# Redistribution of the pair-kernel pieces over the opening of the first chunk in the DLRM tower

A Trainium2 kernel in raw Bass, reviewed for correctness before it was run.

## The reference

~~~python
import numpy as np
import jax
import jax.numpy as jnp
def _softmax(x, axis=-1):
    return jax.nn.softmax(x, axis=axis)
def _gelu(x):
    return jax.nn.gelu(x, approximate=True)
def _silu(x):
    return jax.nn.silu(x)
def _sigmoid(x):
    return jax.nn.sigmoid(x)
def _layernorm(x, axis=-1, eps=1e-05):
    m = jnp.mean(x, axis=axis, keepdims=True)
    v = jnp.var(x, axis=axis, keepdims=True)
    return (x - m) / jnp.sqrt(v + eps)
def _scatter_add(tgt, idx, src, axis=0):
    return tgt.at[idx].add(src)
def _segment_sum(src, seg, n):
    return jax.ops.segment_sum(src, seg, n)
kernel_name = 'mk_dlrm_tower_d1_rec_r8_ef8a60'
def setup_inputs(seed: int=0):
    np.random.seed(seed)
    _w = jnp.asarray
    def _rec_inputs():
        import jax
        import jax.numpy as jnp
        _tk = jax.random.key(seed)
        dense_ctx = jax.random.normal(jax.random.fold_in(_tk, 190), (2048, 16), jnp.float32)
        ids = jnp.stack([jax.random.randint(jax.random.fold_in(_tk, 200 + f), (2048,), 0, v, jnp.int32) for f, v in enumerate([125000, 12500, 12500, 1250, 1250, 125000, 12500, 12500, 1000, 125000, 12500, 12500, 1000, 1000, 1250, 12500, 1000, 12500, 1250, 1000, 1000, 1250, 1000, 1250, 1000, 1250, 1000, 1000, 1000, 1250, 1250, 1000])], axis=1)
        tbl_0 = 0.05 * jax.random.normal(jax.random.fold_in(_tk, 500 + 0), (125000, 64), jnp.float32)
        tbl_1 = 0.05 * jax.random.normal(jax.random.fold_in(_tk, 500 + 1), (12500, 64), jnp.float32)
        tbl_2 = 0.05 * jax.random.normal(jax.random.fold_in(_tk, 500 + 2), (12500, 64), jnp.float32)
        tbl_3 = 0.05 * jax.random.normal(jax.random.fold_in(_tk, 500 + 3), (1250, 64), jnp.float32)
        tbl_4 = 0.05 * jax.random.normal(jax.random.fold_in(_tk, 500 + 4), (1250, 64), jnp.float32)
        tbl_5 = 0.05 * jax.random.normal(jax.random.fold_in(_tk, 500 + 5), (125000, 64), jnp.float32)
        tbl_6 = 0.05 * jax.random.normal(jax.random.fold_in(_tk, 500 + 6), (12500, 64), jnp.float32)
        tbl_7 = 0.05 * jax.random.normal(jax.random.fold_in(_tk, 500 + 7), (12500, 64), jnp.float32)
        tbl_8 = 0.05 * jax.random.normal(jax.random.fold_in(_tk, 500 + 8), (1000, 64), jnp.float32)
        tbl_9 = 0.05 * jax.random.normal(jax.random.fold_in(_tk, 500 + 9), (125000, 64), jnp.float32)
        tbl_10 = 0.05 * jax.random.normal(jax.random.fold_in(_tk, 500 + 10), (12500, 64), jnp.float32)
        tbl_11 = 0.05 * jax.random.normal(jax.random.fold_in(_tk, 500 + 11), (12500, 64), jnp.float32)
        tbl_12 = 0.05 * jax.random.normal(jax.random.fold_in(_tk, 500 + 12), (1000, 64), jnp.float32)
        tbl_13 = 0.05 * jax.random.normal(jax.random.fold_in(_tk, 500 + 13), (1000, 64), jnp.float32)
        tbl_14 = 0.05 * jax.random.normal(jax.random.fold_in(_tk, 500 + 14), (1250, 64), jnp.float32)
        tbl_15 = 0.05 * jax.random.normal(jax.random.fold_in(_tk, 500 + 15), (12500, 64), jnp.float32)
        tbl_16 = 0.05 * jax.random.normal(jax.random.fold_in(_tk, 500 + 16), (1000, 64), jnp.float32)
        tbl_17 = 0.05 * jax.random.normal(jax.random.fold_in(_tk, 500 + 17), (12500, 64), jnp.float32)
        tbl_18 = 0.05 * jax.random.normal(jax.random.fold_in(_tk, 500 + 18), (1250, 64), jnp.float32)
        tbl_19 = 0.05 * jax.random.normal(jax.random.fold_in(_tk, 500 + 19), (1000, 64), jnp.float32)
        tbl_20 = 0.05 * jax.random.normal(jax.random.fold_in(_tk, 500 + 20), (1000, 64), jnp.float32)
        tbl_21 = 0.05 * jax.random.normal(jax.random.fold_in(_tk, 500 + 21), (1250, 64), jnp.float32)
        tbl_22 = 0.05 * jax.random.normal(jax.random.fold_in(_tk, 500 + 22), (1000, 64), jnp.float32)
        tbl_23 = 0.05 * jax.random.normal(jax.random.fold_in(_tk, 500 + 23), (1250, 64), jnp.float32)
        tbl_24 = 0.05 * jax.random.normal(jax.random.fold_in(_tk, 500 + 24), (1000, 64), jnp.float32)
        tbl_25 = 0.05 * jax.random.normal(jax.random.fold_in(_tk, 500 + 25), (1250, 64), jnp.float32)
        tbl_26 = 0.05 * jax.random.normal(jax.random.fold_in(_tk, 500 + 26), (1000, 64), jnp.float32)
        tbl_27 = 0.05 * jax.random.normal(jax.random.fold_in(_tk, 500 + 27), (1000, 64), jnp.float32)
        tbl_28 = 0.05 * jax.random.normal(jax.random.fold_in(_tk, 500 + 28), (1000, 64), jnp.float32)
        tbl_29 = 0.05 * jax.random.normal(jax.random.fold_in(_tk, 500 + 29), (1250, 64), jnp.float32)
        tbl_30 = 0.05 * jax.random.normal(jax.random.fold_in(_tk, 500 + 30), (1250, 64), jnp.float32)
        tbl_31 = 0.05 * jax.random.normal(jax.random.fold_in(_tk, 500 + 31), (1000, 64), jnp.float32)
        _rk = jax.random.fold_in(_tk, 7)
        W_top1 = 0.0441942 * jax.random.normal(jax.random.fold_in(_tk, 801), (512, 512), jnp.float32)
        W_top2 = 0.0441942 * jax.random.normal(jax.random.fold_in(_tk, 802), (512, 256), jnp.float32)
        W_top3 = 0.0625 * jax.random.normal(jax.random.fold_in(_tk, 803), (256, 1), jnp.float32)
        b_top1 = jnp.zeros((512,), jnp.float32)
        b_top2 = jnp.zeros((256,), jnp.float32)
        return (dense_ctx, ids, tbl_0, tbl_1, tbl_2, tbl_3, tbl_4, tbl_5, tbl_6, tbl_7, tbl_8, tbl_9, tbl_10, tbl_11, tbl_12, tbl_13, tbl_14, tbl_15, tbl_16, tbl_17, tbl_18, tbl_19, tbl_20, tbl_21, tbl_22, tbl_23, tbl_24, tbl_25, tbl_26, tbl_27, tbl_28, tbl_29, tbl_30, tbl_31, W_top1, b_top1, W_top2, b_top2, W_top3)
    dense_ctx, ids, tbl_0, tbl_1, tbl_2, tbl_3, tbl_4, tbl_5, tbl_6, tbl_7, tbl_8, tbl_9, tbl_10, tbl_11, tbl_12, tbl_13, tbl_14, tbl_15, tbl_16, tbl_17, tbl_18, tbl_19, tbl_20, tbl_21, tbl_22, tbl_23, tbl_24, tbl_25, tbl_26, tbl_27, tbl_28, tbl_29, tbl_30, tbl_31, W_top1, b_top1, W_top2, b_top2, W_top3 = _rec_inputs()
    def _L0_rec_setup():
        import jax, jax.numpy as jnp
        import numpy as np
        B, F, E = (512, 32, 64)
        P = F * (F - 1) // 2
        key = jax.random.key(seed)
        k1, k2 = jax.random.split(key)
        x = jax.random.normal(k1, (B, F, E), dtype=jnp.float32)
        kernel = jax.random.normal(k2, (E, P, E), dtype=jnp.float32) * 0.05
        return {'x': x, 'kernel': kernel}
    _L0_rec_all = _L0_rec_setup()
    _L0_rec_in = {k: v for k, v in _L0_rec_all.items() if k in ('kernel',)}
    del _L0_rec_all
    return {'dense_ctx': dense_ctx, 'ids': ids, 'tbl_0': tbl_0, 'tbl_1': tbl_1, 'tbl_2': tbl_2, 'tbl_3': tbl_3, 'tbl_4': tbl_4, 'tbl_5': tbl_5, 'tbl_6': tbl_6, 'tbl_7': tbl_7, 'tbl_8': tbl_8, 'tbl_9': tbl_9, 'tbl_10': tbl_10, 'tbl_11': tbl_11, 'tbl_12': tbl_12, 'tbl_13': tbl_13, 'tbl_14': tbl_14, 'tbl_15': tbl_15, 'tbl_16': tbl_16, 'tbl_17': tbl_17, 'tbl_18': tbl_18, 'tbl_19': tbl_19, 'tbl_20': tbl_20, 'tbl_21': tbl_21, 'tbl_22': tbl_22, 'tbl_23': tbl_23, 'tbl_24': tbl_24, 'tbl_25': tbl_25, 'tbl_26': tbl_26, 'tbl_27': tbl_27, 'tbl_28': tbl_28, 'tbl_29': tbl_29, 'tbl_30': tbl_30, 'tbl_31': tbl_31, 'W_top1': W_top1, 'b_top1': b_top1, 'W_top2': W_top2, 'b_top2': b_top2, 'W_top3': W_top3, 'L0_rec_kernel': _L0_rec_in['kernel']}
def reference(dense_ctx, ids, tbl_0, tbl_1, tbl_2, tbl_3, tbl_4, tbl_5, tbl_6, tbl_7, tbl_8, tbl_9, tbl_10, tbl_11, tbl_12, tbl_13, tbl_14, tbl_15, tbl_16, tbl_17, tbl_18, tbl_19, tbl_20, tbl_21, tbl_22, tbl_23, tbl_24, tbl_25, tbl_26, tbl_27, tbl_28, tbl_29, tbl_30, tbl_31, W_top1, b_top1, W_top2, b_top2, W_top3, L0_rec_kernel):
    import jax
    import jax.numpy as jnp
    def _L0_rec_ref(x, kernel):
        import jax, jax.numpy as jnp
        import numpy as np
        B, F, E = (512, 32, 64)
        P = F * (F - 1) // 2
        nf = x.shape[1]
        row_idx, col_idx = np.triu_indices(nf, k=1)
        p = x[:, row_idx, :]
        q = x[:, col_idx, :]
        kp = jnp.einsum('bpe,fpe,bpf->bp', p, kernel, q)
        return kp
    e = jnp.stack([tbl_0[ids[:, 0]], tbl_1[ids[:, 1]], tbl_2[ids[:, 2]], tbl_3[ids[:, 3]], tbl_4[ids[:, 4]], tbl_5[ids[:, 5]], tbl_6[ids[:, 6]], tbl_7[ids[:, 7]], tbl_8[ids[:, 8]], tbl_9[ids[:, 9]], tbl_10[ids[:, 10]], tbl_11[ids[:, 11]], tbl_12[ids[:, 12]], tbl_13[ids[:, 13]], tbl_14[ids[:, 14]], tbl_15[ids[:, 15]], tbl_16[ids[:, 16]], tbl_17[ids[:, 17]], tbl_18[ids[:, 18]], tbl_19[ids[:, 19]], tbl_20[ids[:, 20]], tbl_21[ids[:, 21]], tbl_22[ids[:, 22]], tbl_23[ids[:, 23]], tbl_24[ids[:, 24]], tbl_25[ids[:, 25]], tbl_26[ids[:, 26]], tbl_27[ids[:, 27]], tbl_28[ids[:, 28]], tbl_29[ids[:, 29]], tbl_30[ids[:, 30]], tbl_31[ids[:, 31]]], axis=1)
    z = _L0_rec_ref(e, L0_rec_kernel)
    z = z.reshape(z.shape[0], -1)
    h = jnp.concatenate([z, dense_ctx], axis=1)
    h = jnp.maximum(h @ W_top1 + b_top1, 0.0)
    h = jnp.maximum(h @ W_top2 + b_top2, 0.0)
    y = h @ W_top3
    return y
_drawn_inputs = setup_inputs
def setup_inputs(seed=0):
    import zlib
    import numpy as np
    out = dict(_drawn_inputs(seed))
    spreads = {'b_top1': (0.0, 0.1), 'b_top2': (0.0, 0.1)}
    factors = {'tbl_0': 6.413,
     'tbl_1': 5.931,
     'tbl_2': 5.79,
     'tbl_3': 5.841,
     'tbl_4': 4.74,
     'tbl_5': 6.029,
     'tbl_6': 5.631,
     'tbl_7': 5.011,
     'tbl_8': 5.646,
     'tbl_9': 5.807,
     'tbl_10': 5.564,
     'tbl_11': 5.427,
     'tbl_12': 5.258,
     'tbl_13': 5.173,
     'tbl_14': 5.735,
     'tbl_15': 5.652,
     'tbl_16': 5.334,
     'tbl_17': 5.952,
     'tbl_18': 5.013,
     'tbl_19': 5.405,
     'tbl_20': 5.226,
     'tbl_21': 5.622,
     'tbl_22': 5.976,
     'tbl_23': 5.897,
     'tbl_24': 5.938,
     'tbl_25': 5.478,
     'tbl_26': 5.614,
     'tbl_27': 5.534,
     'tbl_28': 5.855,
     'tbl_29': 5.589,
     'tbl_30': 5.66,
     'tbl_31': 6.04}
    for name, (base, spread) in spreads.items():
        noise = np.random.default_rng([zlib.crc32(name.encode()), seed]).standard_normal(out[name].shape)
        drawn = base * np.exp(spread * noise) if base else spread * noise
        out[name] = jnp.asarray(drawn.astype(out[name].dtype))
    for name, factor in factors.items():
        out[name] = (out[name] * factor).astype(out[name].dtype)
    return out
~~~

## The kernel before

This version passed the check below.

~~~python
from contextlib import ExitStack
import concourse.bass as bass
from concourse import mybir
F32 = mybir.dt.float32
F32R = mybir.dt.float32r
I32 = mybir.dt.int32
ALU = mybir.AluOpType
ACT = mybir.ActivationFunctionType
B, F, E = 2048, 32, 64
DENSE, H1, H2 = 16, 512, 256
P = 128
N = 512
CHUNKS = B // N
TILES = N // P
PAIRS = F // 2
AC_SLOT, AD_SLOT = PAIRS, PAIRS + 1
FOURS = F // 4
SLOTS = PAIRS + 2
def group_list():
    special = {m: [(4 * m + 1, AC_SLOT, m), (4 * m + 2, AD_SLOT, m)] for m in range(FOURS)}
    ac, ad = special[0]
    groups = [ac, ad, (3, 0, None), (2, 2, None), (2, 3, None), (3, 2, None), (3, 3, None)]
    ac, ad = special[1]
    groups += [(4, 0, None), (4, 4, None), (5, 0, None), (5, 4, None), ac]
    groups += [ad, (6, 0, None), (6, 4, None), (7, 0, None), (7, 2, None), (7, 4, None)]
    groups += [(j, k, None) for j in (8, 9) for k in (0, 1)]
    for j in range(10, F):
        if j % 4 == 2:
            groups += [(j, k, None) for k in range(2)] + special[j // 4]
            groups += [(j, k, None) for k in range(2, j // 2 - 1)]
        else:
            groups += [(j, k, None) for k in range(j // 2)]
    kept = [(F - 5, k, None) for k in range(PAIRS - 3 - KEPT, PAIRS - 3)]
    groups = [g for g in groups if g not in kept]
    groups.remove(special[FOURS - 1][0])
    at = groups.index((F - 2, 0, None))
    groups[at:at] = [special[FOURS - 1][0]] + kept
    soon = [(F - 1, k, None) for k in range(4)]
    groups = [g for g in groups if g not in soon]
    at = groups.index((F - 2, EARLY_LAST, None))
    return groups[:at] + soon + groups[at:]
KEPT = 8
EARLY_LAST = 5
def slot_of(group):
    return group[1]
def field_pairs(group):
    j, s, m = group
    if m is None:
        return (2 * s, j), (2 * s + 1, j)
    return (4 * m, j), (4 * m + (2 if s == AC_SLOT else 3), j)
GROUPS = group_list()
DUOS = len(GROUPS) // 2
QUADS = len(GROUPS) // 4
DUO = [sorted(GROUPS[2 * d:2 * d + 2], key=slot_of) for d in range(DUOS)]
Z_QUADS = P // 8
Z_BANKS = -(-QUADS // Z_QUADS)
SUM_ROWS = 2 * (QUADS - (Z_BANKS - 1) * Z_QUADS)
PIECE = 1024
PIECE_GROUPS = PIECE // (2 * E)
PIECES = len(GROUPS) // PIECE_GROUPS
STAGES, LATE_STAGES = 4, 2
EARLY = PIECES - STAGES
BORROWED_SLOT = PAIRS - LATE_STAGES * PIECE // N
ROW_RING = 4
HALF_RING = 4
def half_slots():
    slots = {}
    for j in range(1, F):
        if j % 4 >= 2 and j < F - 2:
            slots[j] = j % 4 - 2
        elif j < 20:
            slots[j] = 3 - j % 4
        else:
            slots[j] = 2 + j % 2
    return slots
HALF_SLOT = half_slots()
def predecessor(j):
    here = [i for i in range(1, j) if HALF_SLOT[i] == HALF_SLOT[j]]
    if here:
        return here[-1], 0
    return [i for i in range(1, F) if HALF_SLOT[i] == HALF_SLOT[j]][-1], 1
def stage_of(p):
    if p < EARLY:
        return p % STAGES, p // STAGES + 1
    return STAGES + (p - EARLY) % LATE_STAGES, (p - EARLY) // LATE_STAGES + 1
def duos_where(test):
    return [d for d in range(DUOS) if any(test(g) for g in DUO[d])]
FIRST_MOVING = {j: duos_where(lambda g: g[0] == j)[0] for j in range(1, F)}
LAST_MOVING = {j: duos_where(lambda g: g[0] == j)[-1] for j in range(1, F)}
LAST_READ = {s: duos_where(lambda g: g[1] == s or g[2] == s // 2)[-1] for s in range(PAIRS)}
SPECIAL_DUO = {m: duos_where(lambda g: g[2] == m)[-1] for m in range(FOURS)}
TOGETHER = 4
LENT = (4,)
STEPS = [(2, 3), (1,)] + [(2 * q, 2 * q + 1) for q in range(2, PAIRS)]
RANK = {j: r + 1 for r, j in enumerate(j for step in STEPS for j in step)}
FIRST_USE = {q: duos_where(lambda g: g[0] // 2 == q or (g[1] if g[2] is None else 2 * g[2] + 1) == q)[0]
             for q in range(PAIRS)}
FIRST_DUO = {q: min(FIRST_MOVING[2 * q], FIRST_MOVING[2 * q + 1]) for q in range(2, PAIRS)}
FIRST_DUO[PAIRS - 1] = FIRST_MOVING[F - 2]
def split_schedule():
    at = {}
    for q in range(2, PAIRS):
        free = max([0] + [LAST_MOVING[i] + 1 for i, last_chunk in map(predecessor, (2 * q, 2 * q + 1))
                          if not last_chunk])
        even = free + 1 + (free + 1) % 2
        first = FIRST_DUO[q]
        at[2 * q] = even if even < first else max(min(free, first), min(even, first - 1))
        at[2 * q + 1] = max(at[2 * q], min(at[2 * q] + 2, FIRST_MOVING[2 * q + 1] - 1))
        if q <= 5:
            for j in (2 * q, 2 * q + 1):
                at[j] = max(LAST_MOVING[predecessor(j)[0]] + 1, FIRST_DUO[q] - 3 + j % 2) if q > 2 else 1
    return at
SPLIT_BEFORE = split_schedule()
TURN_BEFORE = {q: FIRST_DUO[q - 3] if q > 5 else q - 4 for q in range(4, PAIRS)}
FIRST_TURN = {2: 1, 3: 2} | {q: FIRST_DUO[q - 2] + 1 if q in LENT else min(FIRST_USE[q] - 3, SPLIT_BEFORE[2 * q] - 2)
              for q in range(4, PAIRS)}
NEXT_LATE = {LAST_READ[0] + 3: 2, LAST_READ[0] + 4: 3}
FIRST_NEXT_TURN = {FIRST_TURN[PAIRS - 1] + 1: 0, FIRST_TURN[PAIRS - 1] + 2: 1, **NEXT_LATE}
NEXT_TURN = {FIRST_DUO[PAIRS - 3]: 0, FIRST_DUO[PAIRS - 2]: 1, **NEXT_LATE}
NEXT_SPLIT = {LAST_READ[0] + 4: 2, LAST_READ[0] + 6: 3, LAST_MOVING[F - 2] + 3: 1}
STARTING = [8, 14, 20, 20]
SECOND = 20
LAST_PIECES = BORROWED_SLOT - 1
PIECES_BY = {q: min(PIECES, SECOND - (SECOND - PIECES) * (q - 2) // (LAST_PIECES - 2)) for q in range(2, PAIRS)}
def piece_schedule():
    at = {p: min((p - STARTING[1]) // 4, 1) for p in range(STARTING[1], SECOND)}
    for q in range(3, PAIRS):
        start, end = SPLIT_BEFORE[2 * q - 1] + 2, SPLIT_BEFORE[2 * q + 1] + 2
        pieces = range(PIECES_BY[q - 1], PIECES_BY[q])
        for n, p in enumerate(pieces):
            at[p] = start + n * (end - start) // len(pieces)
    return at
PIECE_BEFORE = piece_schedule()
SPILL_BEFORE = {0: 5, 1: 7, 2: FOURS}
COPY_BEFORE = {kb: DUO[2 * (Z_QUADS * (kb + 1) + 1)][-1][0] // 2 + 2 for kb in range(Z_BANKS - 1)}
def z_rows():
    rows, dense = [], 0
    for kb in range(Z_BANKS):
        for r in range(P):
            column_tile, s, half = r // 32, r % 32 // 2, r % 2
            quad = kb * Z_QUADS + s
            if quad < QUADS:
                group = DUO[2 * quad + column_tile // 2][column_tile % 2]
                rows.append(field_pairs(group)[half])
            else:
                rows.append(dense)
                dense += 1
    return rows
def dlrm_tower(nc, ids, tables, pair_kernel, dense, w1, b1, w2, b2, w3, z_dram, out):
    with ExitStack() as ctx:
        def psum(name, shape):
            return ctx.enter_context(nc.psum_tensor(name, shape, F32))
        def sem(name):
            return ctx.enter_context(nc.semaphore(name))
        place = [-(-nc.sbuf_base // 32) * 32]
        def sb(name, shape, dt, at=place):
            width = 4
            for s in shape[1:]:
                width *= s
            t = nc.alloc_sbuf_tensor_at(name, shape, dt, offset=at[0])
            at[0] += -(-width // 32) * 32
            return t
        kernel_at = place[0]
        freed = [place[0]]
        kernel_sb = sb("kernel_sb", [P, len(GROUPS), 2 * E], F32R)
        staged = [nc.alloc_sbuf_tensor_at(f"staged{i}", [P, PIECE], F32, offset=kernel_at + (EARLY + i) * 4 * PIECE)
                  for i in range(STAGES)]
        multiplier = sb("multiplier", [P, SLOTS, N], F32)
        rows = sb("rows", [P, ROW_RING, TILES, 2, E], F32)
        halves = sb("halves", [P, HALF_RING, 2, N], F32R)
        products = sb("products", [P, 4, 2, N], F32)
        sums = sb("sums", [P, N], F32)
        idx = sb("idx", [P, TILES, F], I32)
        identity = sb("identity", [P, P], F32)
        selector = sb("selector", [P, 62], F32)
        w1_sb = sb("w1_sb", [P, 4, H1], F32, freed)
        w2_sb = sb("w2_sb", [P, 4, H2], F32, freed)
        w3_sb = sb("w3_sb", [P, 2, 32], F32, freed)
        b1_sb = sb("b1_sb", [P, 4], F32, freed)
        b2_sb = sb("b2_sb", [P, 2], F32, freed)
        z_sb = sb("z_sb", [P, CHUNKS, Z_BANKS, N], F32, freed)
        h1_sb = sb("h1_sb", [P, 2, 4, N], F32, freed)
        h2_sb = sb("h2_sb", [P, CHUNKS, 2, N], F32, freed)
        y_sb = sb("y_sb", [P, N], F32, freed)
        freed_duo = -(-(freed[0] - kernel_at) // (4 * 2 * E * 2))
        y_ps = [psum(f"y_ps{i}", [P, 2, N]) for i in range(2)]
        sum_ps = [psum(f"sum_ps{i}", [P, N]) for i in range(2)]
        turned = [psum(f"turned{i}", [P, N]) for i in range(2)]
        ids_landed = sem("ids_landed")
        rows_landed = [sem(f"rows_landed{i}") for i in range(ROW_RING)]
        pool_passed = sem("pool_passed")
        sync_passed = sem("sync_passed")
        identity_cleared = sem("identity_cleared")
        identity_made = sem("identity_made")
        selector_cleared = sem("selector_cleared")
        selector_made = sem("selector_made")
        kernel_landed = [sem(f"kernel_landed{i}") for i in range(STAGES + LATE_STAGES)]
        kernel_high = sem("kernel_high")
        kernel_split = sem("kernel_split")
        pair_turned = sem("pair_turned")
        pair_stored = sem("pair_stored")
        special_stored = sem("special_stored")
        field_high = sem("field_high")
        field_split = sem("field_split")
        field_ready = sem("field_ready")
        field_moved = sem("field_moved")
        duo_ready = sem("duo_ready")
        duo_multiplied = sem("duo_multiplied")
        quad_summed = sem("quad_summed")
        bank_copied = sem("bank_copied")
        bank_spilled = sem("bank_spilled")
        dense_placed = sem("dense_placed")
        weights_landed = sem("weights_landed")
        z_landed = [sem(f"z_landed{c}") for c in range(CHUNKS)]
        h1_ready = sem("h1_ready")
        h1_kept = sem("h1_kept")
        h2_ready = sem("h2_ready")
        h2_kept = sem("h2_kept")
        y_ready = sem("y_ready")
        y_kept = sem("y_kept")
        out_written = sem("out_written")
        SPILLED = (Z_BANKS - 1 + 4) * 16
        def loaded(p, lo, hi):
            stage = stage_of(p)[0]
            if stage < STAGES:
                return staged[stage][lo:hi, :]
            at = BORROWED_SLOT + (stage - STAGES) * PIECE // N
            return multiplier[lo:hi, at:at + PIECE // N, :].rearrange("p s n -> p (s n)")
        def kept(p, lo, hi):
            return kernel_sb[lo:hi, p * PIECE_GROUPS:(p + 1) * PIECE_GROUPS, :].rearrange("p g e -> p (g e)")
        block = ctx.enter_context(nc.Block())
        @block.gpsimd
        def _(pool):
            def make_identity():
                nc.gpsimd.memset(identity[:], 0.0).then_inc(identity_cleared, 1)
                pool.wait_ge(identity_cleared, 1)
                nc.gpsimd.affine_select(out=identity[:], in_=identity[:], compare_op=ALU.not_equal, fill=1.0, base=0,
                                        pattern=[[-1, P]], channel_multiplier=1).then_inc(identity_made, 1)
            def gather(c, first):
                if not first:
                    for s in range(ROW_RING):
                        pool.wait_ge(rows_landed[s], c * (PAIRS // ROW_RING) * 2 * TILES * 16)
                        pool.sem_inc(pool_passed, 1)
                src = ids[:, 0] if first else ids[:, bass.ds(c, 1)].rearrange("p o t f -> p (o t) f")
                pool.dma_start(idx[:], src).then_inc(ids_landed, 16)
                if first:
                    make_identity()
                pool.wait_ge(ids_landed, c * 16 + 16)
                pool.sem_inc(pool_passed, 1)
                for q in range(PAIRS):
                    if not first or q >= ROW_RING:
                        pool.wait_ge(pair_turned, c * PAIRS + (q - ROW_RING + 1))
                        pool.sem_inc(pool_passed, 1)
                    for h in range(2):
                        j = 2 * q + h
                        for t in range(TILES):
                            pool.indirect_dma_start(rows[:, q % ROW_RING, t, h, :], None, tables[j],
                                                    bass.IndirectOffsetOnAxis(ap=idx[:, t, j:j + 1], axis=0)
                                                    ).then_inc(rows_landed[q % ROW_RING], 16)
            gather(0, True)
            with pool.Fori(1, CHUNKS) as c:
                gather(c, False)
        @block.sync
        def _(sp):
            def load(p):
                stage, uses = stage_of(p)
                if uses > 1:
                    sp.wait_ge(kernel_split, p + 1 - (STAGES if p < EARLY else LATE_STAGES))
                for half in range(2):
                    sp.dma_start(loaded(p, half * E, half * E + E), pair_kernel[p]).then_inc(kernel_landed[stage], 16)
            def special(c, m, first):
                sp.wait_ge(pair_stored, c * PAIRS + 2 * m + 2)
                sp.sem_inc(sync_passed, 1)
                if m:
                    sp.wait_ge(duo_multiplied, c * DUOS + SPECIAL_DUO[m - 1] + 1)
                elif not first:
                    sp.wait_ge(duo_multiplied, (c - 1) * DUOS + SPECIAL_DUO[FOURS - 1] + 1)
                low, high = slice(0, E), slice(E, P)
                for slot, source in ((AC_SLOT, low), (AD_SLOT, high)):
                    sp.dma_start(multiplier[low, slot, :], multiplier[low, 2 * m, :]).then_inc(special_stored, 16)
                    sp.dma_start(multiplier[high, slot, :], multiplier[source, 2 * m + 1, :]).then_inc(special_stored, 16)
            def spill(c, kb):
                sp.wait_ge(bank_copied, c * Z_BANKS + kb + 1)
                if kb < Z_BANKS - 1:
                    sp.dma_start(z_dram[kb, :, bass.ds(c * N, N)], sums[:]).then_inc(bank_spilled, 16)
                else:
                    for q in range(4):
                        sp.dma_start(z_dram[kb, q * 32:q * 32 + SUM_ROWS, bass.ds(c * N, N)],
                                     sums[q * 32:q * 32 + SUM_ROWS, :]).then_inc(bank_spilled, 16)
            def chunk(c, first):
                loads = 0
                for m in range(FOURS):
                    if first:
                        for p in range(loads, PIECES_BY[2 * m + 1] if m else STARTING[1] + 2):
                            load(p)
                            loads = p + 1
                    for kb in range(Z_BANKS - 1):
                        if SPILL_BEFORE[kb] == m:
                            spill(c, kb)
                    special(c, m, first)
                    if m == 3 and not first:
                        spill(c - 1, Z_BANKS - 1)
                spill(c, Z_BANKS - 2)
            chunk(0, True)
            for q in range(4):
                sp.dma_start(z_dram[Z_BANKS - 1, q * 32 + SUM_ROWS:q * 32 + 32, :],
                             dense[q * 4:q * 4 + 4, :]).then_inc(dense_placed, 16)
            with sp.Fori(1, CHUNKS) as c:
                chunk(c, False)
            sp.wait_ge(duo_ready, (CHUNKS - 1) * DUOS + freed_duo)
            for dst, src in ((w1_sb, w1), (w2_sb, w2), (w3_sb, w3), (b1_sb, b1), (b2_sb, b2)):
                sp.dma_start(dst[:], src).then_inc(weights_landed, 16)
            sp.wait_ge(dense_placed, 4 * 16)
            for c in range(CHUNKS):
                if c == CHUNKS - 1:
                    spill(c, Z_BANKS - 1)
                sp.wait_ge(bank_spilled, (c + 1) * SPILLED)
                sp.dma_start(z_sb[:, c], z_dram[:, :, c * N:c * N + N].rearrange("k p n -> p k n")).then_inc(z_landed[c], 16)
            sp.wait_ge(y_kept, 1)
            sp.dma_start(out.rearrange("o (c n) -> (o c) n", n=N), y_sb[0:P:32, :]).then_inc(out_written, 16)
            sp.wait_ge(out_written, 16)
        @block.tensor
        def _(pe):
            def turn(c, q, first):
                pe.wait_ge(rows_landed[q % ROW_RING], (c * (PAIRS // ROW_RING) + q // ROW_RING + 1) * 2 * TILES * 16)
                if q >= 2 or not first:
                    pe.wait_ge(pair_stored, c * PAIRS + q - 1)
                for t in range(TILES):
                    last = nc.tensor.transpose(turned[q % 2][:, t * P:(t + 1) * P],
                                               rows[:, q % ROW_RING, t].rearrange("p h e -> p (h e)"), identity[:])
                last.then_inc(pair_turned, 1)
            def bilinear(c, d, first):
                if not first or d >= 2:
                    pe.wait_ge(duo_multiplied, c * DUOS + d - 1)
                for bank, group in enumerate(DUO[d]):
                    for half in range(2):
                        last = nc.tensor.matmul(y_ps[d % 2][:, bank, :], kernel_sb[:, GROUPS.index(group), :],
                                                halves[:, HALF_SLOT[group[0]], half, :],
                                                start=(half == 0), stop=(half == 1))
                last.then_inc(duo_ready, 1)
            def add_up(c, quad, first):
                pe.wait_ge(duo_multiplied, c * DUOS + 2 * quad + 2)
                kb, s = quad // Z_QUADS, quad % Z_QUADS
                if s == 0 and not (first and kb < 2):
                    pe.wait_ge(bank_copied, c * Z_BANKS + kb - 1)
                for q in range(4):
                    last = nc.tensor.matmul(sum_ps[kb % 2][32 * q:32 * q + 32, :], selector[:, 30 - 2 * s:62 - 2 * s],
                                            products[:, (2 * quad + q // 2) % 4, q % 2, :],
                                            start=(s == 0), stop=(s == Z_QUADS - 1 or quad == QUADS - 1))
                last.then_inc(quad_summed, 1)
            def chunk(c, first):
                if first:
                    pe.wait_ge(identity_made, 1)
                    turn(c, 0, first)
                    turn(c, 1, first)
                pieces, fields = 0, 0
                for d in range(DUOS):
                    if d in FIRST_NEXT_TURN and first:
                        turn(c + 1, FIRST_NEXT_TURN[d], False)
                    elif d in NEXT_TURN and not first:
                        with pe.If(c < CHUNKS - 1):
                            turn(c + 1, NEXT_TURN[d], False)
                    for q, before in (FIRST_TURN if first else TURN_BEFORE).items():
                        if before == d:
                            turn(c, q, first)
                    if max(RANK[g[0]] for g in DUO[d]) > fields:
                        fields = max(RANK[g[0]] for g in DUO[d])
                        pe.wait_ge(field_ready, c * (F - 1) + fields)
                    if first and d * 2 // PIECE_GROUPS + 1 > pieces:
                        pieces = d * 2 // PIECE_GROUPS + 1
                        pe.wait_ge(kernel_split, pieces)
                    bilinear(c, d, first)
                    if d % 2 and d > 2:
                        add_up(c, d // 2 - 1, first)
                    elif d == 0 and not first:
                        add_up(c - 1, QUADS - 1, False)
            chunk(0, True)
            with pe.Fori(1, CHUNKS) as c:
                chunk(c, False)
            add_up(CHUNKS - 1, QUADS - 1, False)
            def layer1(c):
                pe.wait_ge(z_landed[c], 16)
                for n in range(4):
                    if c:
                        pe.wait_ge(h1_kept, (c - 1) * 4 + n + 1)
                    else:
                        pe.wait_ge(duo_multiplied, CHUNKS * DUOS)
                    for kb in range(4):
                        last = nc.tensor.matmul(y_ps[n // 2][:, n % 2, :], w1_sb[:, kb, n * P:n * P + P],
                                                z_sb[:, c, kb, :], start=(kb == 0), stop=(kb == 3))
                    last.then_inc(h1_ready, 1)
            def layer2(c):
                pe.wait_ge(h1_kept, 4 * c + 4)
                for n in range(2):
                    if c:
                        pe.wait_ge(h2_kept, (c - 1) * 2 + n + 1)
                    else:
                        pe.wait_ge(bank_copied, CHUNKS * Z_BANKS)
                    for kb in range(4):
                        last = nc.tensor.matmul(sum_ps[n][:], w2_sb[:, kb, n * P:n * P + P], h1_sb[:, c % 2, kb, :],
                                                start=(kb == 0), stop=(kb == 3))
                    last.then_inc(h2_ready, 1)
            def layer3():
                pe.wait_ge(h2_kept, 2 * CHUNKS)
                for kb in range(2):
                    for c in range(CHUNKS):
                        last = nc.tensor.matmul(turned[0][32 * c:32 * c + 32, :], w3_sb[:, kb, :], h2_sb[:, c, kb, :],
                                                start=(kb == 0), stop=(kb == 1))
                last.then_inc(y_ready, 1)
            pe.wait_ge(weights_landed, 5 * 16)
            for step in range(CHUNKS + 1):
                if step < CHUNKS:
                    layer1(step)
                if step >= 1:
                    layer2(step - 1)
            layer3()
        @block.scalar
        def _(act):
            def kernel_piece_high(p):
                stage, uses = stage_of(p)
                act.wait_ge(kernel_landed[stage], uses * 32)
                if p >= EARLY:
                    act.wait_ge(kernel_split, EARLY)
                nc.scalar.activation(kept(p, 0, P), loaded(p, 0, P), ACT.Copy).then_inc(kernel_high, 1)
            def copy(dst, src):
                return nc.scalar.activation(dst, src, ACT.Copy)
            def half(h):
                return slice(h * E, h * E + E)
            def store(c, q, first):
                act.wait_ge(pair_turned, c * PAIRS + q + 1)
                if not first:
                    act.wait_ge(duo_multiplied, (c - 1) * DUOS + LAST_READ[q] + 1)
                elif q == BORROWED_SLOT:
                    act.wait_ge(kernel_split, PIECES)
                copy(multiplier[:, q, :], turned[q % 2][:]).then_inc(pair_stored, 1)
            def prepare(c, fields, first):
                own = {j: half(j % 2) for j in fields}
                other = {j: half(1 - j % 2) for j in fields}
                for j in fields:
                    before, last_chunk = predecessor(j)
                    if not last_chunk:
                        act.wait_ge(duo_ready, c * DUOS + LAST_MOVING[before] + 1)
                    elif not first:
                        act.wait_ge(duo_ready, (c - 1) * DUOS + LAST_MOVING[before] + 1)
                    act.wait_ge(pair_stored, c * PAIRS + j // 2 + 1)
                    copy(halves[own[j], HALF_SLOT[j], 0, :], multiplier[own[j], j // 2, :]).then_inc(field_high, 1)
                for j in fields:
                    act.wait_ge(field_high, c * (F - 1) + RANK[j])
                    copy(halves[other[j], HALF_SLOT[j], 0, :], halves[own[j], HALF_SLOT[j], 0, :].bitcast(F32))
                    act.wait_ge(field_split, c * (F - 1) + RANK[j])
                    copy(halves[other[j], HALF_SLOT[j], 1, :],
                         halves[own[j], HALF_SLOT[j], 1, :].bitcast(F32)).then_inc(field_ready, 1)
            def prepare_pair(c, q, first):
                (e, o), (low, high) = (HALF_SLOT[2 * q], HALF_SLOT[2 * q + 1]), (half(0), half(1))
                act.wait_ge(duo_ready, c * DUOS + LAST_MOVING[predecessor(2 * q)[0]] + 1)
                act.wait_ge(pair_stored, c * PAIRS + q + 1)
                copy(halves[:, e, 0, :], multiplier[:, q, :]).then_inc(field_high, 2)
                act.wait_ge(duo_ready, c * DUOS + LAST_MOVING[predecessor(2 * q + 1)[0]] + 1)
                act.wait_ge(field_high, c * (F - 1) + RANK[2 * q + 1])
                for n in range(2):
                    if n == 1:
                        act.wait_ge(field_split, c * (F - 1) + RANK[2 * q + 1])
                    copy(halves[high, o, n, :], halves[high, e, n, :].bitcast(F32))
                    copy(halves[low, o, n, :], halves[high, e, n, :].bitcast(F32)).then_inc(field_moved, 1)
                act.wait_ge(field_moved, (c * (PAIRS - TOGETHER) + q - TOGETHER + 1) * 2)
                for n in range(2):
                    last = copy(halves[high, e, n, :], halves[low, e, n, :].bitcast(F32))
                last.then_inc(field_ready, 2)
            def copy_bank(c, kb, first):
                act.wait_ge(quad_summed, c * QUADS + min(Z_QUADS * (kb + 1), QUADS))
                if not first or kb:
                    act.wait_ge(bank_spilled, c * SPILLED + kb * 16)
                nc.scalar.activation(sums[:], sum_ps[kb % 2][:], ACT.Copy).then_inc(bank_copied, 1)
            def chunk(c, first):
                def starting(q):
                    if first:
                        for p in range(STARTING[q - 1] if q else 0, STARTING[q]):
                            kernel_piece_high(p)
                    store(c, q, first)
                starting(0)
                starting(1)
                prepare(c, (2, 3), first)
                if first:
                    prepare(c, (1,), first)
                starting(2)
                starting(3)
                if not first:
                    prepare(c, (1,), first)
                if first:
                    for p in range(STARTING[-1], SECOND):
                        kernel_piece_high(p)
                for q in range(2, PAIRS):
                    for kb in range(Z_BANKS - 1):
                        if COPY_BEFORE[kb] == q:
                            copy_bank(c, kb, first)
                    if first and q + 1 in LENT:
                        store(c, q + 1, first)
                    if q < TOGETHER:
                        prepare(c, (2 * q, 2 * q + 1), first)
                    else:
                        prepare_pair(c, q, first)
                    if first and q + 1 < PAIRS:
                        for p in range(PIECES_BY[q], PIECES_BY[q + 1]):
                            kernel_piece_high(p)
                    if not first and q + 2 < PAIRS:
                        store(c, q + 2, first)
                    if first and 3 < q + 1 < PAIRS and q + 1 not in LENT:
                        store(c, q + 1, first)
                    if q == 4 and not first:
                        copy_bank(c - 1, Z_BANKS - 1, False)
                for kb in range(Z_BANKS - 1):
                    if COPY_BEFORE[kb] >= PAIRS:
                        copy_bank(c, kb, first)
            chunk(0, True)
            with act.Fori(1, CHUNKS) as c:
                chunk(c, False)
            copy_bank(CHUNKS - 1, Z_BANKS - 1, False)
            def keep1(c):
                if c >= 2:
                    act.wait_ge(h2_ready, 2 * (c - 1))
                for n in range(4):
                    act.wait_ge(h1_ready, 4 * c + n + 1)
                    nc.scalar.activation(h1_sb[:, c % 2, n, :], y_ps[n // 2][:, n % 2, :], ACT.Relu,
                                         bias=b1_sb[:, n:n + 1]).then_inc(h1_kept, 1)
            def keep2(c):
                for n in range(2):
                    act.wait_ge(h2_ready, 2 * c + n + 1)
                    nc.scalar.activation(h2_sb[:, c, n, :], sum_ps[n][:], ACT.Relu,
                                         bias=b2_sb[:, n:n + 1]).then_inc(h2_kept, 1)
            act.wait_ge(weights_landed, 5 * 16)
            for step in range(CHUNKS + 1):
                if step < CHUNKS:
                    keep1(step)
                if step >= 1:
                    keep2(step - 1)
        @block.vector
        def _(dve):
            nc.vector.memset(selector[:], 0.0).then_inc(selector_cleared, 1)
            dve.wait_ge(selector_cleared, 1)
            nc.vector.memset(selector[0:E, 30:31], 1.0).then_inc(selector_made, 1)
            nc.vector.memset(selector[E:P, 31:32], 1.0).then_inc(selector_made, 1)
            def kernel_piece_low(p):
                dve.wait_ge(kernel_high, p + 1)
                nc.vector.tensor_tensor(kept(p, E, P), loaded(p, E, P), kept(p, E, P).bitcast(F32),
                                        ALU.subtract).then_inc(kernel_split, 1)
            def split(c, j):
                if j // 2 >= TOGETHER:
                    dve.wait_ge(field_high, c * (F - 1) + RANK[j + 1])
                    at = slice(0, P)
                else:
                    dve.wait_ge(field_high, c * (F - 1) + RANK[j])
                    at = slice(j % 2 * E, j % 2 * E + E)
                nc.vector.tensor_tensor(halves[at, HALF_SLOT[j], 1, :], multiplier[at, j // 2, :],
                                        halves[at, HALF_SLOT[j], 0, :].bitcast(F32), ALU.subtract).then_inc(field_split, 2 if j // 2 >= TOGETHER else 1)
            def multiply(c, d, first):
                if not first or d >= 4:
                    dve.wait_ge(quad_summed, c * QUADS + d // 2 - 1)
                dve.wait_ge(duo_ready, c * DUOS + d + 1)
                s0, s1 = (slot_of(g) for g in DUO[d])
                if s0 == s1:
                    for bank in range(2):
                        last = nc.vector.tensor_tensor(products[:, d % 4, bank, :], y_ps[d % 2][:, bank, :],
                                                       multiplier[:, s0, :], ALU.mult)
                else:
                    last = nc.vector.tensor_tensor(products[:, d % 4], y_ps[d % 2][:],
                                                   multiplier[:, s0:s1 + 1:s1 - s0, :], ALU.mult)
                last.then_inc(duo_multiplied, 1)
            def chunk(c, first):
                if first:
                    for p in range(STARTING[1]):
                        kernel_piece_low(p)
                    for j in (2, 3, 1):
                        split(c, j)
                pairs, fours = 0, 0
                for d in range(DUOS):
                    if d in NEXT_SPLIT and first:
                        split(c + 1, NEXT_SPLIT[d])
                    elif d in NEXT_SPLIT:
                        with dve.If(c < CHUNKS - 1):
                            split(c + 1, NEXT_SPLIT[d])
                    for p in range(STARTING[1], PIECES):
                        if first and PIECE_BEFORE[p] == d:
                            kernel_piece_low(p)
                    for j in range(4, F):
                        if SPLIT_BEFORE[j] == d and (j < 2 * TOGETHER or j % 2 == 0):
                            split(c, j)
                    for _, s, m in DUO[d]:
                        if m is None and s + 1 > pairs:
                            pairs = s + 1
                            dve.wait_ge(pair_stored, c * PAIRS + pairs)
                        elif m is not None and m + 1 > fours:
                            fours = m + 1
                            dve.wait_ge(special_stored, (c * FOURS + fours) * 64)
                    multiply(c, d, first)
            chunk(0, True)
            with dve.Fori(1, CHUNKS) as c:
                chunk(c, False)
            dve.wait_ge(y_ready, 1)
            nc.vector.tensor_copy(y_sb[:], turned[0][:]).then_inc(y_kept, 1)
def kernel(**inputs):
    import numpy as np
    import concourse.bacc as bacc
    from concourse.bass_utils import run_bass_kernel_spmd
    pair_number = {}
    for i in range(F):
        for j in range(i + 1, F):
            pair_number[i, j] = len(pair_number)
    ids = np.ascontiguousarray(np.asarray(inputs["ids"]).reshape(CHUNKS, TILES, P, F).transpose(2, 0, 1, 3))
    by_pair = np.asarray(inputs["L0_rec_kernel"]).transpose(1, 0, 2)
    k = np.stack([by_pair[pair_number[i, j]] if i < j else by_pair[pair_number[j, i]].T
                  for g in GROUPS for i, j in field_pairs(g)], axis=1).reshape(E, PIECES, PIECE)
    pair_kernel = np.ascontiguousarray(k.transpose(1, 0, 2))
    pairs = len(pair_number)
    w1_rows = [pair_number[min(r), max(r)] if isinstance(r, tuple) else pairs + r for r in z_rows()]
    w1 = np.ascontiguousarray(np.asarray(inputs["W_top1"])[w1_rows].reshape(4, P, H1).transpose(1, 0, 2))
    w2 = np.ascontiguousarray(np.asarray(inputs["W_top2"]).reshape(4, P, H2).transpose(1, 0, 2))
    w3 = np.ascontiguousarray(np.broadcast_to(np.asarray(inputs["W_top3"]).reshape(2, P).T[:, :, None], (P, 2, 32)))
    b1 = np.ascontiguousarray(np.asarray(inputs["b_top1"]).reshape(4, P).T)
    b2 = np.ascontiguousarray(np.asarray(inputs["b_top2"]).reshape(2, P).T)
    dense = np.ascontiguousarray(np.asarray(inputs["dense_ctx"]).T)
    arrays = {"ids": ids, "pair_kernel": pair_kernel, "dense": dense, "w1": w1, "b1": b1, "w2": w2, "b2": b2, "w3": w3}
    for f in range(F):
        arrays[f"tbl_{f}"] = np.ascontiguousarray(inputs[f"tbl_{f}"])
    nc = bacc.Bacc("TRN2", target_bir_lowering=False, num_devices=1)
    ap = {n: nc.dram_tensor(n + "_dram", a.shape, mybir.dt.from_np(a.dtype), kind="ExternalInput").ap()
          for n, a in arrays.items()}
    z_dram = nc.dram_tensor("z_dram", (Z_BANKS, P, B), F32, kind="Internal").ap()
    out = nc.dram_tensor("out_dram", (1, B), F32, kind="ExternalOutput").ap()
    dlrm_tower(nc, ap["ids"], [ap[f"tbl_{f}"] for f in range(F)], ap["pair_kernel"], ap["dense"], ap["w1"], ap["b1"],
               ap["w2"], ap["b2"], ap["w3"], z_dram, out)
    r = run_bass_kernel_spmd(nc, [{n + "_dram": a for n, a in arrays.items()}], core_ids=[0])
    return r.results[0]["out_dram"].reshape(B, 1)
~~~

## The change

In the first chunk the scalar engine interleaves two jobs: rounding the staged pair-kernel pieces, and copying the first transposed field pairs out of PSUM. The new `STARTING` list puts fewer pieces ahead of each of the first four pair stores, so those pairs, and the fields prepared from them, become available sooner. One piece of the opening twenty now follows the fourth store. The vector engine's subtraction schedule and the sync engine's load split both derive from the same list and move with it.

~~~diff
--- before.py
+++ after.py
@@ -117,9 +117,9 @@
 NEXT_LATE = {LAST_READ[0] + 3: 2, LAST_READ[0] + 4: 3}
 FIRST_NEXT_TURN = {FIRST_TURN[PAIRS - 1] + 1: 0, FIRST_TURN[PAIRS - 1] + 2: 1, **NEXT_LATE}
 NEXT_TURN = {FIRST_DUO[PAIRS - 3]: 0, FIRST_DUO[PAIRS - 2]: 1, **NEXT_LATE}
 NEXT_SPLIT = {LAST_READ[0] + 4: 2, LAST_READ[0] + 6: 3, LAST_MOVING[F - 2] + 3: 1}
-STARTING = [8, 14, 20, 20]
+STARTING = [7, 12, 17, 19]
 SECOND = 20
 LAST_PIECES = BORROWED_SLOT - 1
 PIECES_BY = {q: min(PIECES, SECOND - (SECOND - PIECES) * (q - 2) // (LAST_PIECES - 2)) for q in range(2, PAIRS)}
 def piece_schedule():
~~~

## The check

The check is the build for the chip, then a run in the instruction-level simulator with its race detector on. The run must end, and the outputs must be finite and agree with the reference within bounds. The ways it can end:

A. it passes
B. a data race: two accesses to the same memory (SBUF, PSUM or DRAM) that nothing orders, a PSUM bank conflict among them
C. a semaphore race: a wait that different increments can meet, or an increment or clear that is not ordered with a wait and can change what the wait sees
D. deadlock or hang: instructions wait on each other for ever, whether the build finds the cycle, the simulator stops, or the run times out
E. NaN or inf turns up in an output or on the way
F. wrong values: finite, but they differ from the reference by more than the check allows
G. a read of memory that was never written or still holds another tile's data, or an access out of bounds
H. the build refuses the kernel: no space, an operand or instruction that the hardware rules do not allow, or a check of the builder such as low-precision accumulation
I. the chip stops the program with an error

## The review, before the run

The constants work out to 248 groups, `DUOS` 124, `PIECES` 31, `EARLY` 27, `SECOND` 20 and `PIECES_BY[3]` 22. Six lines read `STARTING`, all for the first chunk.

**Coverage and order of pieces.**
- ACT runs pieces 0–6, store 0, 7–11, store 1, `prepare` of (2, 3) and (1,), 12–16, store 2, 17–18, store 3. `range(STARTING[-1], SECOND)` then gives 19, and 20 onward follow as before. Every piece appears once, in rising order, so `dve.wait_ge(kernel_high, p + 1)` still names its piece.
- DVE runs `range(STARTING[1])` = 0–11 and then splits 2, 3, 1. `piece_schedule` puts 12–15 before duo 0 and 16–19 before duo 1. Keys 12–30 all exist, so `PIECE_BEFORE[p]` cannot fail.
- SP loads 0–13 before `special(0, 0)` (`STARTING[1] + 2`) and 14–21 after it.

**Deadlock, the main risk.** Three engines and the four-deep staging ring wait on one another.
- Load 13 needs `kernel_split` 10. ACT rounds pieces 0–11 before store 1, with only store 0 between them. That store needs `turn(0, 0)`, which depends on the gather and the identity alone.
- `special(0, 0)` needs `pair_stored` 2, and store 1 precedes ACT piece 12. Loads 14 and 15, now behind this wait, need `kernel_split` 11 and 12. DVE supplies both before its first split.
- `prepare` of 2, 3 and 1 needs those splits. DVE reaches them once `kernel_high` is 12, which ACT has already given.
- Load 16 needs `kernel_split` 13, which is DVE piece 12 before duo 0. It needs only `kernel_high` 13. Pieces 12–15 on ACT wait for no new store.
- Store 2 needs `turn(0, 2)`, at PE duo 1. PE duo 0 needs `field_ready` 3 and `kernel_split` 1, both available.
- DVE now blocks before duo 1 on piece 19 (`kernel_high` 20), which ACT does only after store 3. Store 3 needs `turn(0, 3)`, placed at PE duo 2 ahead of `bilinear`. PE reaches it without `duo_multiplied`, because `if not first or d >= 2` exempts duos 0 and 1, and `add_up` starts at duo 3. The turn itself needs only its gathered rows and `pair_stored` 2.
- Load 19 needs `kernel_split` 16, which is DVE piece 15 at duo 0. Loads 20 and 21 need 17 and 18.
- DVE's splits of 4 and 5 come after piece 19 at duo 1. ACT's `prepare` of (4, 5) also comes after its piece 19. The two orders agree.

**Staging reuse.** A load into a used stage waits for `kernel_split` of the piece four earlier, or two earlier in the two late stages. That increment follows the DVE read and, through `kernel_high`, the ACT read. `kernel_landed[stage]` counts 32 per use, and the next use cannot start before the earlier wait has passed. The DMA skill page's warning about two transfers in flight on one semaphore does not bite, because both halves are awaited in full.

**Overlays.** `staged` lies over pieces 27–30 and `multiplier` slots 12–15 lend space. The guards `act.wait_ge(kernel_split, EARLY)` and `act.wait_ge(kernel_split, PIECES)` do not use `STARTING`. `PIECES_BY` from 20 up is unchanged.

**PSUM.** `turned[q % 2]` is written again only after `pair_stored` reaches q − 1, and read only after `pair_turned`. Neither wait moves relative to its own access.

**PE kernel reads.** `pe.wait_ge(kernel_split, pieces)` asks for `d // 4 + 1`, and DVE runs far ahead of that.

**Special slots.** DVE awaits `special_stored` 64 at duo 0. SP issues those copies before loads 14–21, so the staging ring cannot hold them back.

**Later chunks.** The ACT and DVE uses are guarded by `first`, and so is the SP load loop. Increment totals stay at 31 for `kernel_high` and `kernel_split` and 64 for `pair_stored`.

**Numerics, shapes, space.** No operand, dtype or allocation changes, and each piece gets the same arithmetic.

The place that deserves least trust is the wait on piece 19 at DVE duo 1, because it now hangs on store 3. It resolves because `turn(0, 3)` precedes the first PE wait on `duo_multiplied`.

A 93%, B 2%, C 1%, D 2%, E 0%, F 1%, G 1%, H 0%, I 0%.

Forecast: A

## The result

The version passed the check.

## An earlier try

An earlier version of this change failed with a data race:

~~~text
RaceCondition: Single-core race (core 0)
WRITE(kernel_sb_49) without proper synchronization with prior op WRITE(kernel_sb_49) which is DVE instruction #31, but this WRITE is only synchronized with DVE instructions through #28.
Prior Instruction I-4997 : DVE TensorTensor wait:S[kernel_high]>=20 out=[dt.float32r@kernel_sb_49_set+2051072:[[31744, 64], [1, 1024]]] in=[dt.float32@staged3_53_set+65536:[[1024, 64], [1, 1024]], dt.float32@kernel_sb_49_set+2051072:[[31744, 64], [1, 1024]]] op=AluOpType.subtract  update:S[kernel_split]++1
Current Instruction I-4148 : ACT Activation wait:S[kernel_landed3]>=160 out=[dt.float32r@kernel_sb_49_set+19456:[[31744, 128], [1, 1024]]] in=[dt.float32@staged3_53_set:[[1024, 128], [1, 1024]], 0, 1, 0] func=ActivationFunctionType.Copy  update:S[kernel_high]++1
~~~

From that version to this one:

~~~diff
--- before.py
+++ after.py
@@ -118,8 +118,8 @@
 FIRST_NEXT_TURN = {FIRST_TURN[PAIRS - 1] + 1: 0, FIRST_TURN[PAIRS - 1] + 2: 1, **NEXT_LATE}
 NEXT_TURN = {FIRST_DUO[PAIRS - 3]: 0, FIRST_DUO[PAIRS - 2]: 1, **NEXT_LATE}
 NEXT_SPLIT = {LAST_READ[0] + 4: 2, LAST_READ[0] + 6: 3, LAST_MOVING[F - 2] + 3: 1}
-STARTING = [8, 14, 20, 20]
-SECOND = 19
+STARTING = [7, 12, 17, 19]
+SECOND = 20
 LAST_PIECES = BORROWED_SLOT - 1
 PIECES_BY = {q: min(PIECES, SECOND - (SECOND - PIECES) * (q - 2) // (LAST_PIECES - 2)) for q in range(2, PAIRS)}
 def piece_schedule():
~~~

## Why

**The pieces must be handed over once each.** ACT walks the opening pieces with two ranges, `range(STARTING[q - 1] if q else 0, STARTING[q])` and `range(STARTING[-1], SECOND)`. It then takes the rest with `range(PIECES_BY[q], PIECES_BY[q + 1])`, which begins at `PIECES_BY[2]`, and that equals `SECOND`. The ranges join only while `STARTING[-1]` is at most `SECOND`. With `[7, 12, 17, 19]` and 20 they give 0–18, then 19, then 20 onward.

**The earlier try decides this.** It held `STARTING = [8, 14, 20, 20]` and `SECOND = 19`. `range(20, 19)` is empty without complaint, and `PIECES_BY` gives 19 at q = 2 and 21 at q = 3. ACT therefore rounded piece 19 before store 2 and again after `prepare` of (4, 5).

The tool message agrees. The ACT write starts at element 19456, which is 19 × 1024, and waits `S[kernel_landed3]>=160`, which is stage 3 in its fifth use. The DVE subtract starts at 2051072, which is 64 × 31744 + 19456. It is the low half of the same piece, and it waits `S[kernel_high]>=20`, a count that the first rounding had already supplied.

The DVE numbers agree too, if DVE instructions are counted from one:
- three memsets and pieces 0–13 end at #17, and the splits of 2, 3 and 1 end at #20;
- pieces 14–17 and the duo 0 multiply end at #25;
- piece 18 is #26, the splits of 4 and 5 are #27 and #28, and the multiplies of duos 1 and 2 are #29 and #30;
- piece 19, due before duo 3, is #31.

ACT's last tie to DVE was the `field_split` wait for field 5, which is #28. The detector names exactly #31 and #28.

Besides the race, a second rounding adds one `kernel_high` increment. Every later `dve.wait_ge(kernel_high, p + 1)` could then pass one piece early. That consequence was not run, because the detector stopped first.

**Why the passing version orders the same two writes.** Piece p is written by ACT once and by DVE once, in that order, tied by `kernel_high` at p + 1. The p-th wait names the p-th increment because ACT rounds in rising order and nothing repeats.

**Ring of staging buffers.** `sp.wait_ge(kernel_split, p + 1 - (STAGES if p < EARLY else LATE_STAGES))` makes a load wait for the DVE read of the previous piece in that stage. The ACT read comes before that through `kernel_high`.

**Liveness.** The longest new chain is DVE's piece 19 at duo 1, which needs ACT's piece 19. In ACT's code that stands after store 3, which needs `turn(0, 3)`. PE issues that turn at duo 2 before `bilinear` waits on `duo_multiplied`. Had the turn stood after that wait, PE would have waited for DVE's duo 0 multiply, which DVE issues before piece 19. The wait at the next duo, for duo 1, is the one that would have closed a cycle (not run).

Loads 14 and 15 now join loads 16–21 behind `special(c, 0)`, which needs `pair_stored` 2. ACT gives that after piece 11, which is loaded before `special`.

**What is settled and what is not.** The passing version and the earlier try differ in all of `STARTING` and in `SECOND`. The kernel before, which passed, differs from the earlier try in `SECOND` alone, 20 against 19, so that pair of runs ties the race to `SECOND` falling below `STARTING[-1]`. The message's addresses and counts point to the repeated piece. No timing is shown, so whether the opening became shorter is open.

## On a chip

The pass shows that the opening is ordered and live under the simulator; no chip run and no timing is shown. The DMA skill page warns that when two transfers in flight share a semaphore, a count that would cover the first can be reached before the first has landed. The code waits for `uses * 32` on each stage, which is both halves in full, before it reads. Whether the new spread of pieces saves time on a chip rests on nothing shown.

## The review in hindsight

The forecast was right. The deciding step was the first one, "Coverage and order of pieces", which wrote out ACT's ranges as 0–6, 7–11, 12–16, 17–18, 19 and 20 onward and concluded that "Every piece appears once, in rising order". That is the property whose loss produced the race in the earlier try.

The deadlock walk also holds. It placed store 3, `turn(0, 3)` and DVE's piece 19 in code order before concluding that they resolve.

One modest flaw is where it put the least trust: "the wait on piece 19 at DVE duo 1". The seam between `STARTING[-1]`, `SECOND` and `PIECES_BY[2]` is more fragile. An empty Python range hides a list that overshoots, and the next range then repeats a piece. The review checked the numbers there but did not state the condition, that `STARTING[-1]` must not exceed `SECOND`, on which the coverage depends.

## What to carry to other kernels

When work is dealt out by several consecutive ranges built from separate constants, write out the union for the new numbers and check that each index occurs once and in rising order. A range whose start passes its stop is silently empty, and if the next range starts at that stop the overlap is done twice.

Where a consumer waits for a count such as p + 1, a repeated producer can leave its second write unordered against that consumer, as the race here shows. After that, trace each moved wait in the code order of every engine for a cycle.
